# A change to a kernel

A Trainium2 kernel in raw Bass. Each change is traced through the code before it is run; then its result is given, and at the end why.

## The inputs

The reference program's inputs, by name, type and shape:

~~~text
x: float32 [4, 256, 128]
ctx_768: float32 [4, 512, 96]
L0_xattn_Wq: float32 [128, 512]
L0_xattn_Wk: float32 [96, 512]
L0_xattn_Wv: float32 [96, 512]
L0_xattn_Wo: float32 [512, 128]
L0_xattn_bo: float32 [128]
L0_ffn_w1: float32 [128, 512]
L0_ffn_b1: float32 [512]
L0_ffn_w2: float32 [512, 128]
L0_ffn_b2: float32 [128]
L1_xattn_Wq: float32 [128, 128]
L1_xattn_bq: float32 [128]
L1_xattn_Wk: float32 [96, 128]
L1_xattn_bk: float32 [128]
L1_xattn_Wv: float32 [96, 128]
L1_xattn_bv: float32 [128]
L1_xattn_W1: float32 [128, 256]
L1_xattn_b1: float32 [256]
L1_xattn_W2: float32 [256, 128]
L1_xattn_b2: float32 [128]
L1_ffn_Wg: float32 [128, 8]
L1_ffn_W1: float32 [8, 128, 512]
L1_ffn_W2: float32 [8, 512, 128]
L1_ffn_W3: float32 [8, 128, 512]
~~~

## The kernel

This version passes the check below. Parts that the changes do not touch are left out, as marked.

~~~python
from contextlib import ExitStack
import concourse.bass as bass
from concourse import mybir
ALU = mybir.AluOpType
ACT = mybir.ActivationFunctionType
F32 = mybir.dt.float32
F16 = mybir.dt.float16
I32 = mybir.dt.int32
AX_X = mybir.AxisListType.X
P = 128
B = 4
S = 256
T = 2
C = 512
CD = 96
KT = C // P
# ... lines 17 to 19 left out
FF = 4
E = 8
# ... lines 22 to 26 left out
SEL0 = 64
SEL1 = 96
VW = DH1 + 1
# ... lines 30 to 35 stand in the diff
        "ident": 3.46, "down0": 0.76, "q1_ln": 5.19, "q1_xn": 5.34, "q1_xT": 1.66, "q1": 9.34, "k1": 2.61,
        "bounce": 9.52, "sT": 0.08, "oT": (4.08, 0.82), "aT": (3.6, 0.93), "y0": (3.23, 1.35), "v0": (4.7, 1.22),
        "k0": (-3.25, 0.76), "q0_ln": -6.62, "q0_xn": -1.88, "q0_xT": -0.3, "q0": (0.99, 0.95), "v1": 0.3,
        "zeros": -0.77, "wipe": -3.06, "init": (1.9, 2.63), "stack": 2.57, "rows": 3.42},
# ... lines 40 to 48 left out
SHIFTED = {
# ... lines 50 to 114 left out
    (7, 'max'): (9.36, 1.6), (7, 'nodes'): 4.83, (7, 'oT'): (0.36, 2.23), (7, 'oT1'): (4.08, 0.44),
    (7, 'place'): 12.22, (7, 'q1'): 12.16, (7, 'q1_ln'): 10.64, (7, 'q1_xT'): 16.15, (7, 'q1_xn'): 1.87,
    (7, 'rank'): 10.22, (7, 'round'): 2.49, (7, 'route'): 19.43, (7, 'rows'): 0.8, (7, 'sT'): 3.64,
# ... lines 118 to 129 stand in the diff
        heads = H0 if it < B else H1
        if place >= heads:
            it, place = it + 1, place - heads
        placed.append((it, place, len(placed), step))
    first = [("init", 0), ("warm", 10), ("ln", "q0", 0), ("split_w", 0), ("cT", 0), ("warm", 6), ("xn", "q0", 0), ("k0", 0, 0), ("warm", 4), ("xT", "q0", 0), ("k0", 0, 1), ("k0", 0, 2), ("k0", 0, 3),
# ... lines 135 to 145 left out
    for it in range(2 * B):
# ... lines 147 to 149 left out
        def step(name, *what, n=0):
            place = SHIFTED.get((it, name), at[name])
# ... lines 152 to 220 left out
        if it == 2 * B - 2:
# ... lines 222 to 226 left out
            for q in range(GROUPS):
                step("gT", "gT", 0, q, n=q)
    order = [what for _, _, _, what in sorted(placed)]
# ... lines 230 to 238 stand in the diff
                ("xT", "q1", b), ("q1", b), ("y1", b), ("ln", "ex", b), ("xn", "ex", b), ("xT", "ex", b), ("logits", b)]
        at = [order.index(what) for what in turn]
        assert at == sorted(at), turn
    return order
# ... lines 243 to 253 left out
def build(nc, t, out):
    ctx = ExitStack()
    with ctx:
        def sb(name, shape, dt=F32):
            return ctx.enter_context(nc.sbuf_tensor(name, shape, dt))
        def sem(name):
            return ctx.enter_context(nc.semaphore(name))
        def sems(name, n):
            return [sem(f"{name}{i}") for i in range(n)]
        ident = sb("ident", [P, P])
        x_sb = sb("x_sb", [P, B * T, P])
        cT = sb("cT", [CD, 2, B * C], F16)
# ... lines 266 to 291 left out
        qS = sb("qS", [P, 2, H1, S], F16)
        kx = sb("kx", [P, 2, M0, C], F16)
        qx = sb("qx", [P, 2, M0, S], F16)
        v0 = sb("v0", [P, 2, KT, H0 * DH0])
        VR = VW * H1 + 32 - VW
        v1 = v0[:, 0, :, :].rearrange("p k n -> p (k n)")[:, 0:2 * KT * VR].rearrange("p (b k n) -> p b k n", b=2, k=KT)
        stage = v0[:, 1, 0:2, :]
        probs = sb("probs", [P, 8, KT * S])
        raw = probs[:, 0:2, :].rearrange("p a b -> p (a b)")[:, 0:B * KT * CD].rearrange("p (c d) -> p c d", d=CD)
        wc_in = probs[0:CD, 2:4, :].rearrange("p a b -> p (a b)")[:, 0:2 * H0 * DH0 + 2 * P]
        xn = sb("xn", [P, 2, T, P])
        xT = sb("xT", [P, 2, S])
        late = kS[:, 0, :, :].rearrange("p h n -> p (h n)").bitcast(F32)
        room = kx[:, :, :, :].rearrange("p s m n -> p (s m n)").bitcast(F32)
        at = [0]
        def part(n, dt=F32):
            n = -(-n * (2 if dt is F16 else 4) // 4)
            at[0] += n
            v = room[:, at[0] - n:at[0]]
            return v if dt is F32 else v.bitcast(dt)
        xe = qx[:, :, :, :].rearrange("p s m n -> p (s m n)").bitcast(F32).rearrange("p (t n) -> p t n", n=P)
# ... lines 313 to 321 left out
        osb = sb("osb", [P, 4, S])
# ... lines 323 to 327 left out
        lg = part(9 * NT * E).rearrange("p (i t e) -> p i t e", i=9, t=NT)
        mask = part(NT * E, F16).rearrange("p (t e) -> p t e", e=E)
        tiles_of = part(4 * E).rearrange("p (i e) -> p i e", e=E)
        turn = part(SLOTS)
# ... lines 332 to 344 stand in the diff
        fixed = [v.rearrange("p (i n) -> p i n", n=FF * S) for v in (
            kS[:, 1, :, :].rearrange("p h n -> p (h n)").bitcast(F32), region[:, 16384:24576].bitcast(F32))]
# ... lines 347 to 364 stand in the diff
        ld_x, ld_c = sems("ld_x", 2), sems("ld_c", 2)
        ld_wk0, ld_w0, ld_wc, ld_w1, ld_w2 = (sem(f"ld_{n}") for n in ("wk0", "w0", "wc", "w1", "w2"))
        wc_hi, wc_split, c_hi = sem("wc_hi"), sem("wc_split"), sem("c_hi")
        ld_stage = sems("ld_stage", 2)
        stage_free = sem("stage_free")
        stack_copied = sem("stack_copied")
        warm_set = sem("warm_set")
        const_pe, zero_kb, stack_init = sem("const_pe"), sem("zero_kb"), sem("stack_init")
        misc_full = sems("misc_full", 4)
        misc_free = sems("misc_free", 4)
        ln_var, ln_rstd, ln_xn = sem("ln_var"), sem("ln_rstd"), sem("ln_xn")
        k_hi, q_hi = sem("k_hi"), sem("q_hi")
        kA_landed, qA_landed = sems("kA_landed", 2), sems("qA_landed", 2)
        kB_landed, qB_landed = sem("kB_landed"), sem("qB_landed")
        kS_landed, qS_landed = sems("kS_landed", 2), sems("qS_landed", 2)
        k_bounced, q_bounced = sem("k_bounced"), sem("q_bounced")
        rows_set = sem("rows_set")
        sc_full, sc_free = sems("sc_full", 2), sems("sc_free", 2)
        sums_set = sem("sums_set")
        av_done, o_free = sem("av_done"), sem("o_free")
        f0b1_set, breaks, nodes, hidden = sem("f0b1_set"), sem("breaks"), sem("nodes"), sem("hidden")
        gate_dif, gate_exp, ex_kept = sem("gate_dif"), sem("gate_exp"), sem("ex_kept")
        mask_set, slots_set, experts_set = sem("mask_set"), sem("slots_set"), sem("experts_set")
        zeroed, sent, taken_hi = sem("zeroed"), sem("sent"), sem("taken_hi")
        ld_taken = sems("ld_taken", GROUPS)
        gu_full, sg_done, hp_done, hT_full, hh_done, hl_done = (sem(n) for n in ("gu_full", "sg_done", "hp_done", "hT_full", "hh_done", "hl_done"))
# ... lines 391 to 405 stand in the diff
                pe.wait_ge(misc_free[bank], use - 1)
            misc[key] = (bank, use)
            return p_misc[:, bank, :], misc_full[bank]
        def misc_wait(eng, key):
            bank, use = misc[key]
            eng.wait_ge(misc_full[bank], use)
            return p_misc[:, bank, :], misc_free[bank]
        def misc_done(eng, key):
            bank, use = misc[key]
            eng.wait_ge(misc_free[bank], use)
# ... lines 416 to 421 left out
        def _(pe):
            def transposes(key, parts):
                ps, full = misc_take(pe, key)
                at = 0
                for src in parts:
                    k, m = src.shape
                    last = pe.transpose(ps[0:m, at:at + k], src, ident[0:k, 0:k])
                    at += k
                last.then_inc(full, 1)
            def context(b):
# ... lines 432 to 436 left out
            def warm(n):
# ... lines 438 to 440 left out
            def keys0(b, m):
# ... lines 442 to 445 left out
                ps, full = misc_take(pe, ("k0", b, m))
                for i, (ws, cs) in enumerate(((0, 0), (1, 0), (0, 1))):
                    last = pe.matmul(ps, wc[:, ws, m * P:(m + 1) * P], cT[:, cs, b * C:(b + 1) * C], start=(i == 0), stop=(i == 2))
                last.then_inc(full, 1)
            def values0(b, kt):
                if b == 0 and kt == 0:
                    pe.wait_ge(wc_split, 2)
                ps, full = misc_take(pe, ("v0", b, kt))
                for i, (cs, ws) in enumerate(((0, 0), (0, 1), (1, 0))):
                    last = pe.matmul(ps, cT[:, cs, b * C + kt * P:b * C + (kt + 1) * P], wc[:, ws, H0 * DH0:2 * H0 * DH0],
                                     start=(i == 0), stop=(i == 2))
                last.then_inc(full, 1)
# ... lines 458 to 464 stand in the diff
                    pe.wait_ge(ld_w0, 16)
                misc_done(pe, ("xT", "q0", b))
                ps, full = misc_take(pe, ("q0", b, i))
# ... lines 468 to 470 left out
                last.then_inc(full, 1)
            def maxima(layer, b, h):
# ... lines 473 to 483 left out
                for i in range(T):
                    ps, full = misc_take(pe, ("max", layer, b, h, i))
                    pe.matmul(ps, q[:, i * P:(i + 1) * P], k, start=True, stop=True).then_inc(full, 1)
            def rows(layer, b, g):
# ... lines 488 to 491 left out
            def scores(layer, b, h):
# ... lines 493 to 593 left out
            def queries1(b):
                n = norms.index(("q1", b))
                misc_done(pe, ("xT", "q1", b))
                ps, full = misc_take(pe, ("q1", b))
# ... lines 598 to 606 left out
            def up1(b):
                misc_done(pe, ("aT1", b))
                ps, full = misc_take(pe, ("h1", b))
                for f in range(2):
                    last = pe.matmul(ps[:, f * S:(f + 1) * S], f1w1[:, f * P:(f + 1) * P], aT[:, 0:S], start=True, stop=True)
                last.then_inc(full, 1)
            def down1(b):
                misc_done(pe, ("h1", b))
                ps, full = misc_take(pe, ("y1", b))
# ... lines 616 to 619 left out
                last.then_inc(full, 1)
            def logits(b):
                n = norms.index(("ex", b))
                misc_done(pe, ("xT", "ex", b))
                ps, full = misc_take(pe, ("logits", b))
                for i in range(T):
                    last = pe.matmul(ps[:, i * E:(i + 1) * E], xT[:, n % 2, i * P:(i + 1) * P], wg[:, :], start=True, stop=True)
                last.then_inc(full, 1)
            def count(half):
                pe.wait_ge(mask_set, half + 1)
                if half == 0:
                    pe.wait_ge(consts_set, 1)
                ps, full = misc_take(pe, ("count", half))
                pe.matmul(ps[:, 0:NT * E], before[:, :], mask[:, :, :].rearrange("p i e -> p (i e)"), start=True, stop=False)
                for i in range(NT - 1):
                    n = NT - 1 - i
                    pe.matmul(ps[:, (i + 1) * E:NT * E], all_ones[:, :], mask[:, i, :].unsqueeze(1).broadcast_to([P, n, E]),
                              start=False, stop=(i == NT - 2))
                for i in range(NT):
                    last = pe.matmul(ps[:, NT * E:NT * E + E], all_ones[:, :], mask[:, i, :], start=(i == 0), stop=(i == NT - 1))
# ... lines 640 to 646 stand in the diff
                    pe.wait_ge(experts_set, half + 1)
                misc_done(pe, ("gT", half, j // 4))
                chosen[k] = pe.value_load(expert_id[0:1, half, j:j + 1], min_val=0, max_val=E - 1)
                if k == 0:
                    pe.wait_ge(stage_free, 3 * E)
                    ring["short"] = True
                    for i in range(2):
                        pe.wait_ge(misc_free[i], ring[i])
# ... lines 655 to 663 left out
            def hidden_t(k):
                pe.wait_ge(hp_done, k + 1)
                if k == 0:
                    pe.wait_ge(o_free, 6 * B)
                if k >= 2:
                    pe.wait_ge(hl_done, k - 1)
# ... lines 670 to 677 stand in the diff
                    pe.matmul(ps[:, 0:2 * P], hh[:, k % 2, 0, f * P:(f + 1) * P], w, start=(f == 0), stop=False)
                for f in range(FF):
                    w = ew2[:, bass.ds(chosen[k], 1), f, 0, :].rearrange("p e n -> p (e n)")
# ... lines 681 to 687 stand in the diff
            for kind, *at in order:
                if kind in steps:
                    steps[kind](*at)
        @block.vector
        def _(dve):
            chain = [0]
            def link(ins):
                chain[0] += 1
                ins.then_inc(dve_chain, 1)
                dve.wait_ge(dve_chain, chain[0])
# ... lines 698 to 708 left out
            def normed(kind, b):
                n = norms.index((kind, b))
                dve.wait_ge(ln_rstd, n + 1)
                if n >= 2:
                    misc_done(dve, ("xT", *norms[n - 2]))
# ... lines 714 to 720 stand in the diff
            def split_w(n):
                cols = slice(0, H0 * DH0) if n == 0 else slice(H0 * DH0, None)
                dve.wait_ge(wc_hi, n + 1)
                dve.tensor_tensor(wc[:, 1, cols], wc_in[:, cols], wc[:, 0, cols], ALU.subtract).then_inc(wc_split, 1)
            def context(b):
                dve.wait_ge(c_hi, b + 1)
                ps, free = misc_wait(dve, ("cT", b))
                cols = slice(b * C, (b + 1) * C)
                dve.tensor_tensor(cT[:, 1, cols], ps[0:CD, :], cT[:, 0, cols], ALU.subtract).then_inc(free, 1)
            def keys0(b, m):
                dve.wait_ge(k_hi, b * M0 + m + 1)
                ps, free = misc_wait(dve, ("k0", b, m))
                dve.tensor_tensor(kx[:, 1, m, :], ps, kx[:, 0, m, :], ALU.subtract).then_inc(free, 1)
            def queries0(b, i):
                dve.wait_ge(q_hi, b * 2 + i + 1)
                ps, free = misc_wait(dve, ("q0", b, i))
                dve.tensor_tensor(qx[:, 1, 2 * i:2 * i + 2, :].rearrange("p m n -> p (m n)"), ps,
                                  qx[:, 0, 2 * i:2 * i + 2, :].rearrange("p m n -> p (m n)"), ALU.subtract).then_inc(free, 1)
            def maxima(layer, b, h):
                for i in range(T):
                    ps, free = misc_wait(dve, ("max", layer, b, h, i))
                    dve.tensor_reduce(mx[:, b % 2, i, h:h + 1], ps, AX_X, ALU.max).then_inc(free, 1)
            def init(n):
# ... lines 744 to 747 left out
            def rows(layer, b, g):
                heads = slice(4 * g, 4 * g + 4)
                dst = qB[SEL0:SEL0 + 4, b % 2, heads, :] if layer == 0 else qS[SEL1:SEL1 + 4, b % 2, heads, :]
                misc_done(dve, ("rows", layer, b, g))
                dve.tensor_copy(dst, mrow[:, :].unsqueeze(1).broadcast_to([4, 4, S])).then_inc(rows_set, 1)
                dve.wait_ge(rows_set, group_number(layer, b, g) + 1)
            def sums_t(b):
                ps, free = misc_wait(dve, ("sT", b))
                dve.reciprocal(rden[:, :, 0:H0], ps.rearrange("p (i h r) -> p i h r", i=T, r=32)[:, :, :, 0]).then_inc(free, 1)
                misc_done(dve, ("sT", b))
            def heads_t(b, i):
                ps, free = misc_wait(dve, ("oT", b, i))
# ... lines 760 to 842 left out
                def wide(v):
                    return v.unsqueeze(2).broadcast_to([P, NT, E])
# ... lines 845 to 853 left out
            def compare(half):
                prob = lg[:, 3, :, :]
                for i in range(NT):
                    this = prob[:, i, :].unsqueeze(2).broadcast_to([P, E, E])
                    other = prob[:, i, :].unsqueeze(1).broadcast_to([P, E, E])
# ... lines 859 to 868 left out
            def best(half):
# ... lines 870 to 876 left out
            def place(half):
                tiles, first, end, part = (tiles_of[:, i, :] for i in range(4))
                pos, slotted, this, other = (lg[:, i, :, :] for i in (6, 7, 8, 1))
                high, both = slot[:, 1, :], slot[:, 2, :]
                def wide(v):
                    return v.unsqueeze(2).broadcast_to([P, NT, E])
                if half == 0:
                    dve.wait_ge(consts_set, 1)
                ps, free = misc_wait(dve, ("count", half))
# ... lines 886 to 889 left out
                dve.scalar_tensor_tensor(pos, first.unsqueeze(1).broadcast_to([P, NT, E]), float(P),
                                         ps[:, 0:NT * E].rearrange("p (i e) -> p i e", i=NT), ALU.mult, ALU.add).then_inc(free, 1)
                misc_done(dve, ("count", half))
                link(dve.scalar_tensor_tensor(slotted, pos, 1.0, mask[:, :, :], ALU.add, ALU.mult))
# ... lines 894 to 910 stand in the diff
                at = slice(4 * q * P, min(4 * q + 4, SLOTS) * P)
                dve.tensor_tensor(takenT[half][:, 1, at], ps[:, 0:at.stop - at.start], takenT[half][:, 0, at], ALU.subtract).then_inc(free, 1)
            def product(k):
# ... lines 914 to 916 left out
                dve.tensor_tensor(hp[:, k % 2, :], sg[:, k % 2, :], p_sc[:, k % 2, :], ALU.mult).then_inc(hp_done, 1)
            def low(k):
                dve.wait_ge(hh_done, k + 1)
                dve.tensor_tensor(hh[:, k % 2, 1, :], p_o[:, k % 2, :], hh[:, k % 2, 0, :], ALU.subtract).then_inc(hl_done, 1)
# ... lines 921 to 927 stand in the diff
                dve.wait_ge(picked[i], 16 * 2 * (half + 1))
                tokens = x_sb[:, half * NT + i, :]
                link(dve.scalar_tensor_tensor(tokens, picks[half][:, 0, i, :], share[:, half, 0, i:i + 1], tokens, ALU.mult, ALU.add))
                dve.scalar_tensor_tensor(tokens, picks[half][:, 1, i, :], share[:, half, 1, i:i + 1], tokens, ALU.mult, ALU.add).then_inc(mixed, 1)
            dve.memset(warm_in.bitcast(F32), 0.0).then_inc(warm_set, 1)
# ... lines 933 to 939 stand in the diff
        @block.scalar
        def _(act):
            def copy_out(dst, key, src=lambda ps: ps):
                ps, free = misc_wait(act, key)
                act.copy(dst, src(ps)).then_inc(free, 1)
            def split_w(n):
# ... lines 946 to 954 left out
            def context(b):
                ps, _free = misc_wait(act, ("cT", b))
                act.copy(cT[:, 0, b * C:(b + 1) * C], ps[0:CD, :]).then_inc(c_hi, 1)
            def keys0(b, m):
                if b and m == 0:
                    stacked(act, b)
                ps, _free = misc_wait(act, ("k0", b, m))
                act.copy(kx[:, 0, m, :], ps).then_inc(k_hi, 1)
            def values0(b, kt):
                copy_out(v0[:, b % 2, kt, :], ("v0", b, kt))
            def xt(kind, b):
                n = norms.index((kind, b))
                copy_out(xT[:, n % 2, :], ("xT", kind, b), lambda ps: ps[:, 0:S])
            def queries0(b, i):
                if b and i == 0:
                    stacked(act, b)
                ps, _free = misc_wait(act, ("q0", b, i))
                act.copy(qx[:, 0, 2 * i:2 * i + 2, :].rearrange("p m n -> p (m n)"), ps).then_inc(q_hi, 1)
            def rows(layer, b, g):
# ... lines 974 to 977 left out
            def softmax(layer, b, h):
# ... lines 979 to 1014 left out
            def keys1(b):
# ... lines 1016 to 1020 left out
                act.activation(kx[:, 0, 0, :], ps, ACT.Identity, bias=bk1[:, 0:1]).then_inc(k_hi, 1)
            def queries1(b):
# ... lines 1023 to 1026 left out
                ps, _free = misc_wait(act, ("q1", b))
                act.activation(qx[:, 0, 0, :], ps[:, 0:S], ACT.Identity, bias=bq1[:, 0:1]).then_inc(q_hi, 1)
            def heads_back1(b):
                copy_out(aT[:, 0:S], ("aT1", b), lambda ps: ps[:, 0:S])
            def up1(b):
                ps, free = misc_wait(act, ("h1", b))
                act.activation(ssb[:, 0, :], ps[:, 0:S], ACT.Relu, bias=f1b1[:, 0:1])
                act.activation(ssb[:, 1, :], ps[:, S:2 * S], ACT.Relu, bias=f1b1[:, 1:2]).then_inc(free, 1)
# ... lines 1035 to 1037 left out
            def taken_t(half, q):
                at = slice(4 * q * P, min(4 * q + 4, SLOTS) * P)
                ps, _free = misc_wait(act, ("gT", half, q))
# ... lines 1041 to 1043 left out
            def gated(k):
# ... lines 1045 to 1049 left out
                act.activation(sg[:, k % 2, :], p_misc[:, k % 2, :], ACT.Silu).then_inc(sg_done, 1)
            def high(k):
                act.wait_ge(hT_full, k + 1)
                if k >= 2:
                    misc_wait(act, ("ym", k - 2))
                act.copy(hh[:, k % 2, 0, :], p_o[:, k % 2, :]).then_inc(hh_done, 1)
            def result(k):
                ps, _free = misc_wait(act, ("ym", k))
# ... lines 1058 to 1064 stand in the diff
                if kind in steps:
                    steps[kind](*at)
        @block.gpsimd
        def _(pool):
            chain = [0]
            def link(ins):
                chain[0] += 1
                ins.then_inc(pool_chain, 1)
                pool.wait_ge(pool_chain, chain[0])
# ... lines 1074 to 1082 left out
            def init(n):
# ... lines 1084 to 1102 left out
            def sums(b, h):
# ... lines 1104 to 1109 left out
                tiles = [probs[:, h % 8, kt * S:(kt + 1) * S] for kt in range(KT)]
                link(pool.tensor_tensor(psums[:, h % 4, :], tiles[0], tiles[1], ALU.add))
                link(pool.tensor_tensor(psums[:, h % 4, :], psums[:, h % 4, :], tiles[2], ALU.add))
                pool.tensor_tensor(psums[:, h % 4, :], psums[:, h % 4, :], tiles[3], ALU.add).then_inc(sums_set, 1)
                pool.wait_ge(sums_set, u + 1)
# ... lines 1115 to 1134 stand in the diff
            def consts():
                pool.wait_ge(k_bounced, 32 * B)
                pool.memset(all_ones[:, :], 1.0)
# ... lines 1138 to 1142 left out
                last.then_inc(consts_set, 1)
            def split(c):
                w, e = (c % 2, c // 2) if c < 2 * E else (2, c - 2 * E)
                pool.wait_ge(ld_stage[c % 2], 16 * (c // 2 + 1))
                if w < 2:
                    high, low, whole = ew[w][:, e, 0, :], ew[w][:, e, 1, :], stage[:, c % 2, :]
                else:
                    high, low, whole = ew2[:, e, :, 0, :], ew2[:, e, :, 1, :], stage[:, c % 2, :].rearrange("p (f n) -> p f n", f=FF)
                link(pool.tensor_copy(high, whole))
                pool.tensor_tensor(low, whole, high, ALU.subtract).then_inc(stage_free, 1)
# ... lines 1153 to 1162 left out
            steps = {"ln": norm, "sum": sums, "init": init, "send": send, "consts": consts, "pick": pick, "split": split}
# ... lines 1164 to 1167 left out
        def _(sp):
# ... lines 1169 to 1181 left out
            sp.dma_start(x_sb[:, T:, :], t["x"][1:B].rearrange("b (i p) d -> p (b i) d", p=P)).then_inc(ld_x[1], 16)
            def stack0(b):
                def part(dst, src, i, low, landed):
                    sp.dma_start(dst[:, b % 2, i::2, :], src[64 * i:64 * i + 64, low, :, :]).then_inc(landed, 16)
# ... lines 1186 to 1200 left out
            def bounce(b):
# ... lines 1202 to 1206 left out
            def stack1(b):
# ... lines 1208 to 1211 left out
                for i in range(2):
                    heads = slice(8 * i, 8 * i + 8)
                    for scr, dst, landed in ((dk, kS, kS_landed), (dq, qS, qS_landed)):
# ... lines 1215 to 1221 stand in the diff
                misc_done(sp, ("z0", 1))
                sp.wait_ge(stack_init, 5)
                sp.dma_start(kS[3 * DH1:P, 1, :, :], kS[3 * DH1:P, 0, :, :]).then_inc(stack_copied, 16)
            experts = [t["L1_ffn_W1"], t["L1_ffn_W3"], t["L1_ffn_W2"].rearrange("e (f p) d -> e p f d", p=P)]
            def stage_in(c):
# ... lines 1227 to 1233 left out
                dst = stage[:, c % 2, :]
                if w == 2:
                    dst = dst.rearrange("p (f d) -> p f d", f=FF)
                sp.dma_start(dst, experts[w][e]).then_inc(ld_stage[c % 2], 16)
            def fetch(half):
                sp.wait_ge(sent, 16 * 2 * NT * (half + 1))
                if half == 0:
                    sp.wait_ge(sc_full[1], head_number(1, B - 1, 0))
                for q in range(GROUPS):
# ... lines 1243 to 1260 stand in the diff
                sp.dma_start(wo0[:, :, :], t["L0_xattn_Wo"].rearrange("(m p) n -> p m n", p=P)).then_inc(ld_w1, 16)
                sp.dma_start(f0w1[:, :], t["L0_ffn_w1"]).then_inc(ld_w1, 16)
# ... lines 1263 to 1266 left out
                for dst, src in ((wq1, "L1_xattn_Wq"), (f1w1, "L1_xattn_W1"),
                                 (wg, "L1_ffn_Wg"), (f1b1, "L1_xattn_b1"), (bq1, "L1_xattn_bq"), (bk1, "L1_xattn_bk")):
                    sp.dma_start(dst[:, :], t[src]).then_inc(ld_w2, 16)
# ... lines 1270 to 1280 stand in the diff
def kernel(**inputs):
    import numpy as _np
# ... lines 1283 to 1301 left out
~~~

## The check

Each version is built for the chip and then run in the instruction-level simulator with its race detector on. The run must end, and the outputs must be finite and agree with the reference within bounds. A version can fail by a data race, a semaphore race, a deadlock, NaN or inf, wrong values, a read of memory that it has not written, or a refusal by the build. The simulator fills memory that was never written with NaN and refuses most reads of bytes that still belong to an earlier tile.

## Change 1, to the kernel above

~~~diff
--- before.py
+++ after.py
@@ -30,6 +30,7 @@
 NT = B * T // 2
 SLOTS = 2 * NT + E - 1
 GROUPS = -(-SLOTS // 4)
+WIDE = P + 4
 PLACES = {
     0: {"max": (1.86, 0.79), "sum": -0.41, "av": (3.3, 0.77), "f_ln": -2.84, "f_xn": -2.17, "f_xT": 4.05,
         "up0": (1.6, 0.1), "round": 7.85, "floor": 1.73, "nodes": -2.0, "slope": 6.04, "interp": 1.03,
@@ -118,12 +119,14 @@
     (7, 'send'): 24.75, (7, 'shares'): 16.74, (7, 'slope'): 9.45, (7, 'split'): (-0.51, 1.6), (7, 'stack'): 4.54,
     (7, 'stage'): (1.81, 1.72), (7, 'up0'): (-2.99, 0.88), (7, 'v1'): 0.87, (7, 'y0'): (-2.38, 1.92),
     (7, 'y1'): 9.74}
+DIRECT = 23
 REST = [(0.12, 'oT1', 3, 0), (0.72, 'oT1', 3, 1), (1.17, 'aT1', 3), (1.4, 'h1', 3), (1.55, 'y1', 3),
         (1.93, 'ln', 'ex', 3), (2.05, 'xn', 'ex', 3), (3.06, 'xT', 'ex', 3), (3.27, 'logits', 3),
         (3.29, 'route', 1), (3.51, 'shares', 1), (3.63, 'compare', 1), (3.68, 'rank', 1), (4.61, 'best', 1),
         (4.79, 'count', 1), (4.84, 'place', 1), (5.44, 'send', 1), (8.85, 'fetch', 1), (13.62, 'gT', 1, 0),
         (13.86, 'gT', 1, 1), (17.72, 'gT', 1, 2), (18.76, 'gT', 1, 3), (19.42, 'pick', 0), (20.61, 'mix', 0, 0),
-        (21.99, 'mix', 0, 1), (26.65, 'mix', 0, 2), (31.47, 'mix', 0, 3)]
+        (21.99, 'mix', 0, 1), (24.65, 'mix', 0, 2), (26.9, 'mix', 0, 3), (0.3, 'iota'), (19.1, 'tags'),
+        (26.7, 'pick', 1), (28.8, 'mix', 1, 0), (30.3, 'mix', 1, 1), (31.8, 'mix', 1, 2), (33.2, 'mix', 1, 3)]
 def schedule():
     placed = []
     def put(it, place, *step):
@@ -230,9 +233,11 @@
     placed = []
     for k in range(2 * SLOTS):
         placed += [(k, ("gu", k)), (k + 1.3, ("hT", k)), (k + 2.6, ("dn", k))]
+        if k >= DIRECT:
+            placed += [(k - 3.8, ("oh", k)), (k + 3.5, ("add", k))]
     placed += [(at, tuple(what)) for at, *what in REST]
     order += [what for at, what in sorted(placed, key=lambda step: step[0])]
-    order += [("pick", 1)] + [("mix", 1, i) for i in range(NT)]
+    order += [("final", i) for i in range(2)]
     for b in range(B):
         turn = [("y0", b, 1), ("ln", "f", b), ("xn", "f", b), ("xT", "f", b), ("up0", b, 0), ("up0", b, 1), ("round", b), ("floor", b),
                 ("nodes", b), ("slope", b), ("interp", b), ("ident", b), ("down0", b), ("ln", "q1", b), ("xn", "q1", b),
@@ -332,13 +337,20 @@
         past = part(SLOTS * E).rearrange("p (t e) -> p t e", e=E)
         expert = part(SLOTS)
         slot = part(3 * NT).rearrange("p (i t) -> p i t", i=3)
-        taken, takenT0 = late[:, 0:SLOTS * P], late[:, SLOTS * P:2 * SLOTS * P].bitcast(F16)
-        taken = taken.rearrange("p (t n) -> p t n", n=P)
+        taken, takenT0 = late[:, 0:SLOTS * WIDE], late[:, SLOTS * WIDE:SLOTS * (WIDE + P)].bitcast(F16)
+        taken = taken.rearrange("p (t n) -> p t n", n=WIDE)
         before = part(P, F16)
         all_ones = part(P, F16)
         expert_id = part(2 * SLOTS).bitcast(I32).rearrange("p (i t) -> p i t", i=2)
         slot_id = part(4 * NT).bitcast(I32).rearrange("p (h s t) -> p h s t", h=2, s=2)
         share = part(4 * NT).rearrange("p (h s t) -> p h s t", h=2, s=2)
+        LATE = 2 * SLOTS - DIRECT
+        late_tiles = slice(SLOTS - LATE, SLOTS)
+        rows1 = part(NT * WIDE).rearrange("p (t n) -> p t n", n=WIDE)
+        iota = part(NT * P, F16)
+        late_slot, late_eq, late_dif, late_share = (part(LATE) for _ in range(4))
+        def expert_rows(i):
+            return xe[:, i, :] if i < NT else rows1[:, i - NT, 0:P]
         gs = sb("gs", [P, 4, NT])
         tri = sb("tri", [P, E, E])
         comb = sb("comb", [P, NT, E])
@@ -347,18 +359,21 @@
         warm_in = qx[:, 0, 0:2, :].rearrange("p m n -> p (m n)")
         psums = sb("psums", [P, 4, S])
         mrow = sb("mrow", [4, S], F16)
+        hot = [v[:, :, :].rearrange("p a n -> p (a n)").bitcast(F16).rearrange("p (i n) -> p i n", n=NT * P)[:, i, :]
+               for v in (psums, osb) for i in range(4)]
         sg = probs[:, 0, :].rearrange("p (a b) -> p a b", a=2)
         hp = probs[:, 1, :].rearrange("p (a b) -> p a b", a=2)
         hh = probs[:, 2, :].bitcast(F16).rearrange("p (b s n) -> p b s n", b=2, s=2)
         y_low = probs[:, 3, 0:2 * P].rearrange("p (b n) -> p b n", b=2)
         y_sb = probs[:, 3, 2 * P:6 * P].rearrange("p (b n) -> p b n", b=4)
+        y_parts = probs[:, 3, 6 * P:8 * P].bitcast(F16).rearrange("p (b s n) -> p b s n", b=2, s=2)
         picks = [probs[:, i, :].rearrange("p (s i n) -> p s i n", s=2, i=NT) for i in (4, 7)]
         takenT = [v.rearrange("p (s n) -> p s n", s=2)
                   for v in (takenT0, probs[:, 5:7, :].rearrange("p i n -> p (i n)")[:, 0:SLOTS * P].bitcast(F16))]
         p_sc = ctx.enter_context(nc.psum_tensor("p_sc", [P, 2, 512], F32))
         p_o = ctx.enter_context(nc.psum_tensor("p_o", [P, 2, 512], F32))
         p_misc = ctx.enter_context(nc.psum_tensor("p_misc", [P, 4, 512], F32))
-        d_in = [nc.dram_tensor(f"slots_in{i}", (SLOTS * P, P), F32).ap() for i in range(2)]
+        d_in = [nc.dram_tensor(f"slots_in{i}", (SLOTS * P, (P, WIDE)[i]), F32).ap() for i in range(2)]
         d_out = [nc.dram_tensor(f"slots_out{i}", (SLOTS * P, P), F32).ap() for i in range(2)]
         dk = nc.dram_tensor("k_scratch", (B, 3, P, C), F16).ap()
         dq = nc.dram_tensor("q_scratch", (B, 3, P, S), F16).ap()
@@ -391,15 +406,16 @@
         y_half, y_set = sem("y_half"), sem("y_set")
         y_kept, picked = sems("y_kept", 4), sems("picked", NT)
         consts_set = sem("consts_set")
+        hot_set, y_high, y_low_set, y_added, added = (sem(n) for n in ("hot_set", "y_high", "y_low_set", "y_added", "added"))
         mixed = sem("mixed")
         dve_chain, pool_chain = sem("dve_chain"), sem("pool_chain")
         stored = sem("stored")
         order = schedule()
         norms = [tuple(at) for kind, *at in order if kind == "ln"]
         misc = {}
-        ring = {"short": False, 0: 0, 1: 0, 2: 0, 3: 0}
+        ring = {"short": False, "direct": False, 0: 0, 1: 0, 2: 0, 3: 0}
         def misc_take(pe, key):
-            bank = len(misc) % 4 if not ring["short"] else 2 + len(misc) % 2
+            bank = len(misc) % 4 if not ring["short"] else 2 + len(misc) % 2 if not ring["direct"] else 2
             ring[bank] += 1
             use = ring[bank]
             if use > 1:
@@ -458,7 +474,7 @@
             def xt(kind, b):
                 n = norms.index((kind, b))
                 pe.wait_ge(ln_xn, n + 1)
-                transposes(("xT", kind, b), [xn[:, n % 2, i, :] if kind != "ex" else xe[:, b * T + i, :] for i in range(T)])
+                transposes(("xT", kind, b), [xn[:, n % 2, i, :] if kind != "ex" else expert_rows(b * T + i) for i in range(T)])
             def queries0(b, i):
                 n = norms.index(("q0", b))
                 if b == 0 and i == 0:
@@ -640,7 +656,7 @@
                 last.then_inc(full, 1)
             def taken_t(half, q):
                 pe.wait_ge(ld_taken[q], 16 * (half + 1))
-                transposes(("gT", half, q), [taken[:, t, :] for t in range(4 * q, min(4 * q + 4, SLOTS))])
+                transposes(("gT", half, q), [taken[:, t, 0:P] for t in range(4 * q, min(4 * q + 4, SLOTS))])
             def gate_up(k):
                 half, j = k // SLOTS, k % SLOTS
                 if j == 0:
@@ -670,8 +686,24 @@
                 for f in range(FF):
                     last = pe.transpose(p_o[:, k % 2, f * P:(f + 1) * P], hp[:, k % 2, f * P:(f + 1) * P], ident[:, :])
                 last.then_inc(hT_full, 1)
+            def numbers():
+                pe.wait_ge(consts_set, 1)
+                ps, full = misc_take(pe, ("iota",))
+                pe.matmul(ps[:, 0:P], all_ones[:, :], before[:, :], start=True, stop=True)
+                pe.matmul(ps[:, P:P + SLOTS], before[:, :], all_ones[:, 0:SLOTS], start=True, stop=True).then_inc(full, 1)
+            def add_direct(k):
+                pe.wait_ge(hot_set, k - DIRECT + 1)
+                pe.wait_ge(y_low_set, k - DIRECT + 1)
+                for i in range(NT):
+                    for s in range(2):
+                        last = pe.matmul(p_misc[:, 3, i * P:(i + 1) * P], hot[k - DIRECT][:, i * P:(i + 1) * P], y_parts[:, k % 2, s, :],
+                                         start=(k == DIRECT and i == s == 0), stop=(k == 2 * SLOTS - 1 and i == NT - 1 and s == 1))
+                last.then_inc(y_added, 1)
             def down(k):
                 pe.wait_ge(hl_done, k + 1)
+                if k == DIRECT:
+                    ring["direct"] = True
+                    pe.wait_ge(misc_free[3], ring[3])
                 ps, full = misc_take(pe, ("ym", k))
                 for f in range(FF):
                     w = ew2[:, bass.ds(chosen[k], 1), f, :, :].rearrange("p e s n -> p (e s n)")
@@ -681,7 +713,7 @@
                     last = pe.matmul(ps[:, 0:P], hh[:, k % 2, 1, f * P:(f + 1) * P], w, start=False, stop=(f == FF - 1))
                 last.then_inc(full, 1)
             chosen = {}
-            steps = {"count": count, "gT": taken_t, "hT": hidden_t, "warm": warm, "cT": context, "k0": keys0, "v0": values0, "xT": xt, "q0": queries0, "max": maxima, "rows": rows, "sc": scores,
+            steps = {"count": count, "iota": numbers, "add": add_direct, "gT": taken_t, "hT": hidden_t, "warm": warm, "cT": context, "k0": keys0, "v0": values0, "xT": xt, "q0": queries0, "max": maxima, "rows": rows, "sc": scores,
                      "av": attend, "sT": sums_t, "oT": heads_t, "aT": heads_back, "y0": project0, "up0": up0, "down0": down0,
                      "k1": keys1, "v1": values1, "q1": queries1, "oT1": heads_t1, "aT1": heads_back1, "h1": up1, "y1": down1,
                      "logits": logits, "gu": gate_up, "dn": down}
@@ -714,7 +746,7 @@
                 if kind == "ex" and b == 0:
                     dve.wait_ge(q_bounced, 32 * B)
                 for i in range(T):
-                    dst = xn[:, n % 2, i, :] if kind != "ex" else xe[:, b * T + i, :]
+                    dst = xn[:, n % 2, i, :] if kind != "ex" else expert_rows(b * T + i)
                     last = dve.tensor_scalar(dst, x_sb[:, b * T + i, :], meanvar[:, n % 2, i, 0:1],
                                              rstd[:, n % 2, i:i + 1], ALU.subtract, ALU.mult)
                 last.then_inc(ln_xn, 1)
@@ -894,17 +926,57 @@
                 dve.tensor_reduce(high, slotted, AX_X, ALU.max)
                 link(dve.tensor_reduce(both, slotted, AX_X, ALU.add))
                 link(dve.tensor_tensor(slot[:, 0, :], both, high, ALU.subtract))
-                dve.tensor_scalar(slot_id[:, half, :, :], slot[:, 0:2, :], 1.0, None, ALU.subtract).then_inc(slots_set, 1)
+                if half == 0:
+                    dve.tensor_scalar(slot_id[:, half, :, :], slot[:, 0:2, :], 1.0, None, ALU.subtract).then_inc(slots_set, 1)
+                else:
+                    dve.tensor_scalar(rows1[:, :, P + 3], slot[:, 0, :], 1.0, None, ALU.subtract)
+                    both_shares(half, slotted, high, this, other)
+                    link(dve.tensor_copy(rows1[:, :, P + 1:P + 3].rearrange("p t s -> p s t"), share[:, half, :, :]))
+                    dve.tensor_scalar(slot_id[:, half, :, :], slot[:, 0:2, :], 1.0, None, ALU.subtract).then_inc(slots_set, 1)
                 link(dve.tensor_tensor(end, first, tiles, ALU.add))
                 link(dve.tensor_tensor(past[:, :, :], turn[:, :].unsqueeze(2).broadcast_to([P, SLOTS, E]),
                                        end.unsqueeze(1).broadcast_to([P, SLOTS, E]), ALU.is_ge))
                 link(dve.tensor_reduce(expert[:, :], past[:, :, :], AX_X, ALU.add))
                 dve.tensor_scalar(expert_id[:, half, :], expert[:, :], E - 1.0, None, ALU.min).then_inc(experts_set, 1)
-                link(dve.tensor_tensor(this, slotted, wide(high), ALU.is_equal))
+                if half == 0:
+                    both_shares(half, slotted, high, this, other)
+            def both_shares(half, slotted, high, this, other):
+                link(dve.tensor_tensor(this, slotted, high.unsqueeze(2).broadcast_to([P, NT, E]), ALU.is_equal))
                 link(dve.tensor_tensor(this, this, comb[:, :, :], ALU.mult))
                 link(dve.tensor_tensor(other, comb[:, :, :], this, ALU.subtract))
                 dve.tensor_reduce(share[:, half, 0, :], other, AX_X, ALU.add)
                 link(dve.tensor_reduce(share[:, half, 1, :], this, AX_X, ALU.add))
+            def numbers():
+                dve.wait_ge(consts_set, 1)
+                ps, free = misc_wait(dve, ("iota",))
+                for i in range(NT):
+                    dve.tensor_scalar(iota[:, i * P:(i + 1) * P], ps[:, 0:P], float(i * P), None, ALU.add)
+                dve.scalar_tensor_tensor(rows1[:, :, P], turn[:, 0:NT], float(P), ps[:, P:P + NT], ALU.mult, ALU.add)
+                dve.scalar_tensor_tensor(late_slot[:, :], turn[:, late_tiles], float(P), ps[:, P:P + LATE], ALU.mult, ALU.add).then_inc(free, 1)
+                misc_done(dve, ("iota",))
+            def tags():
+                for q in range((SLOTS - LATE) // 4, GROUPS):
+                    dve.wait_ge(ld_taken[q], 16 * 2)
+                token, first, second, slot0 = (taken[:, late_tiles, P + i] for i in range(4))
+                dve.tensor_tensor(late_eq[:, :], slot0, late_slot[:, :], ALU.is_equal)
+                link(dve.tensor_tensor(late_dif[:, :], first, second, ALU.subtract))
+                link(dve.tensor_tensor(late_dif[:, :], late_eq[:, :], late_dif[:, :], ALU.mult))
+                link(dve.tensor_tensor(late_share[:, :], second, late_dif[:, :], ALU.add))
+            def one_hot(k):
+                t = k - SLOTS
+                dve.tensor_scalar(hot[k - DIRECT], iota[:, :], taken[:, t, P:P + 1], None, ALU.is_equal).then_inc(hot_set, 1)
+            def add_direct(k):
+                n = k - DIRECT
+                dve.wait_ge(y_high, n + 1)
+                dve.scalar_tensor_tensor(y_parts[:, k % 2, 1, :], y_sb[:, k % 4, :], late_share[:, n:n + 1], y_parts[:, k % 2, 0, :],
+                                         ALU.mult, ALU.subtract).then_inc(y_low_set, 1)
+            def final(i):
+                if i == 0:
+                    dve.wait_ge(mixed, 2 * NT)
+                    dve.wait_ge(y_added, LATE)
+                half_of = slice(NT + 2 * i, NT + 2 * i + 2)
+                dve.tensor_tensor(x_sb[:, half_of, :], x_sb[:, half_of, :],
+                                  p_misc[:, 3, 2 * i * P:2 * (i + 1) * P].rearrange("p (t n) -> p t n", n=P), ALU.add).then_inc(added, 1)
             def taken_t(half, q):
                 dve.wait_ge(taken_hi, half * GROUPS + q + 1)
                 ps, free = misc_wait(dve, ("gT", half, q))
@@ -921,7 +993,7 @@
             def result(k):
                 dve.wait_ge(y_half, k + 1)
                 if k >= 4:
-                    dve.wait_ge(y_kept[k % 4], 16 * (k // 4))
+                    dve.wait_ge(y_kept[k % 4], 16 * min(k // 4, (DIRECT + 3 - k % 4) // 4))
                 ps, free = misc_wait(dve, ("ym", k))
                 dve.tensor_tensor(y_sb[:, k % 4, :], ps[:, 0:P], y_low[:, k % 2, :], ALU.add).then_inc(free, 1)
             def mix(half, i):
@@ -933,7 +1005,7 @@
             steps = {"split_w": split_w, "cT": context, "ln": norm, "xn": normed, "k0": keys0, "q0": queries0, "init": init, "max": maxima, "rows": rows, "sT": sums_t, "oT": heads_t,
                      "y0": project0, "round": rounded, "floor": floor, "slope": slope, "interp": interp, "ident": identity, "down0": add0,
                      "k1": keys1, "v1": values1, "q1": queries1, "oT1": heads_t1, "y1": add1, "logits": logits, "route": route, "shares": shares, "compare": compare, "rank": rank,
-                     "best": best, "place": place, "gT": taken_t, "gu": product, "hT": low, "dn": result, "mix": mix}
+                     "best": best, "place": place, "iota": numbers, "tags": tags, "oh": one_hot, "add": add_direct, "final": final, "gT": taken_t, "gu": product, "hT": low, "dn": result, "mix": mix}
             for kind, *at in order:
                 if kind in steps:
                     steps[kind](*at)
@@ -1058,7 +1130,15 @@
                 if k >= 2:
                     misc_done(act, ("ym", k - 2))
                 act.copy(y_low[:, k % 2, :], ps[:, P:2 * P]).then_inc(y_half, 1)
-            steps = {"split_w": split_w, "cT": context, "k0": keys0, "v0": values0, "xT": xt, "q0": queries0, "rows": rows, "sc": softmax, "av": outputs,
+            def add_direct(k):
+                n = k - DIRECT
+                misc_done(act, ("ym", k))
+                if n == 0:
+                    act.wait_ge(hot_set, 1)
+                if n >= 2:
+                    act.wait_ge(y_added, n - 1)
+                act.activation(y_parts[:, k % 2, 0, :], y_sb[:, k % 4, :], ACT.Identity, scale=late_share[:, n:n + 1]).then_inc(y_high, 1)
+            steps = {"add": add_direct, "split_w": split_w, "cT": context, "k0": keys0, "v0": values0, "xT": xt, "q0": queries0, "rows": rows, "sc": softmax, "av": outputs,
                      "aT": heads_back, "up0": up0, "nodes": nodes_at, "k1": keys1, "q1": queries1, "aT1": heads_back1, "h1": up1,
                      "shares": shares, "gT": taken_t, "gu": gated, "hT": high, "dn": result}
             for kind, *at in order:
@@ -1115,20 +1195,20 @@
             def send(half):
                 pool.wait_ge(slots_set, half + 1)
                 if half == 0:
-                    pool.wait_ge(zeroed, 32)
+                    pool.wait_ge(zeroed, 48)
                 for i in range(NT):
                     if half or i:
                         pool.wait_ge(sent, 16 * 2 * (half * NT + i))
                     for s in range(2):
                         pool.indirect_dma_start(d_in[half], bass.IndirectOffsetOnAxis(ap=slot_id[:, half, s, i:i + 1], axis=0),
-                                                xe[:, half * NT + i, :], None).then_inc(sent, 16)
+                                                xe[:, i, :] if half == 0 else rows1[:, i, :], None).then_inc(sent, 16)
             def pick(half):
-                last = SLOTS * (half + 1)
+                last = (SLOTS, DIRECT)[half]
                 for s in range(4):
                     pool.wait_ge(y_kept[s], 16 * ((last + 3 - s) // 4))
                 for i in range(NT):
-                    if half == 0 and i:
-                        pool.wait_ge(picked[i - 1], 16 * 2)
+                    if i:
+                        pool.wait_ge(picked[i - 1], 16 * 2 * (half + 1))
                     for s in range(2):
                         pool.indirect_dma_start(picks[half][:, s, i, :], None, d_out[half],
                                                 bass.IndirectOffsetOnAxis(ap=slot_id[:, half, s, i:i + 1], axis=0)).then_inc(picked[i], 16)
@@ -1215,7 +1295,7 @@
                         if dst is qS and i == 0:
                             sp.wait_ge(q_bounced, 32 * (b + 1))
                             if b == 1:
-                                sp.wait_ge(zeroed, 32)
+                                sp.wait_ge(zeroed, 48)
                         view = scr[b].rearrange("s (d h) n -> (s d) h n", h=H1)
                         sp.dma_start(dst[0:3 * DH1, b % 2, heads, :], view[:, heads, :]).then_inc(landed[i], 16)
             def zeros():
@@ -1243,18 +1323,29 @@
                     if half == 1:
                         misc_done(sp, ("gT", 0, q))
                     tiles = slice(4 * q, min(4 * q + 4, SLOTS))
-                    sp.dma_start(taken[:, tiles, :], d_in[half].rearrange("(t p) n -> p t n", p=P)[:, tiles, :]).then_inc(ld_taken[q], 16)
+                    sp.dma_start(taken[:, tiles, 0:(P, WIDE)[half]],
+                                 d_in[half].rearrange("(t p) n -> p t n", p=P)[:, tiles, :]).then_inc(ld_taken[q], 16)
             def keep(k):
+                if k >= DIRECT:
+                    return
                 misc_done(sp, ("ym", k))
                 sp.dma_start(d_out[k // SLOTS].rearrange("(t p) n -> p t n", p=P)[:, k % SLOTS, :], y_sb[:, k % 4, :]).then_inc(y_kept[k % 4], 16)
+            def store_pair(i):
+                sp.wait_ge(added, i + 1)
+                half_of = slice(NT + 2 * i, NT + 2 * i + 2)
+                sp.dma_start(out.rearrange("b (i p) d -> p (b i) d", p=P)[:, half_of, :], x_sb[:, half_of, :]).then_inc(stored, 16)
             def store(half, i):
+                if half == 1:
+                    return
                 sp.wait_ge(mixed, half * NT + i + 1)
                 sp.dma_start(out.rearrange("b (i p) d -> p (b i) d", p=P)[:, half * NT + i, :], x_sb[:, half * NT + i, :]).then_inc(stored, 16)
             def wipe():
                 sp.wait_ge(stack_init, 4)
-                for half in range(2):
-                    sp.dma_start(d_in[half].rearrange("(t p) n -> p t n", p=P),
-                                 qS[:, 1, 0:SLOTS, :].bitcast(F32)).then_inc(zeroed, 16)
+                none = qS[:, 1, :, :].rearrange("p h n -> p (h n)").bitcast(F32)
+                for rows, wide in ((d_in[0], P), (d_in[1], WIDE), (d_out[1][(SLOTS - LATE) * P:SLOTS * P], P)):
+                    n = rows.shape[0] // P
+                    sp.dma_start(rows.rearrange("(t p) n -> p t n", p=P),
+                                 none[:, 0:n * wide].rearrange("p (t n) -> p t n", n=wide)).then_inc(zeroed, 16)
             def rest_of_weights(n):
                 if n != 1:
                     return
@@ -1270,11 +1361,11 @@
                 sp.dma_start(f1w2[:, :, :], t["L1_xattn_W2"].rearrange("(m p) n -> p m n", p=P)).then_inc(ld_w2, 16)
                 sp.dma_start(bv1[:, :], row(t["L1_xattn_bv"])).then_inc(ld_w2, 16)
                 sp.dma_start(f1b2[:, :], row(t["L1_xattn_b2"])).then_inc(ld_w2, 16)
-            steps = {"stack0": stack0, "zeros": zeros, "bounce": bounce, "stack1": stack1, "stage": stage_in, "init": rest_of_weights, "wipe": wipe, "fetch": fetch, "dn": keep, "mix": store}
+            steps = {"stack0": stack0, "zeros": zeros, "bounce": bounce, "stack1": stack1, "stage": stage_in, "init": rest_of_weights, "wipe": wipe, "fetch": fetch, "dn": keep, "mix": store, "final": store_pair}
             for kind, *at in order:
                 if kind in steps:
                     steps[kind](*at)
-            sp.wait_ge(stored, 16 * B * T)
+            sp.wait_ge(stored, 16 * (NT + 2))
 _INS = ['x', 'ctx_768', 'L0_xattn_Wq', 'L0_xattn_Wk', 'L0_xattn_Wv', 'L0_xattn_Wo', 'L0_xattn_bo', 'L0_ffn_w1', 'L0_ffn_b1',
         'L0_ffn_w2', 'L0_ffn_b2', 'L1_xattn_Wq', 'L1_xattn_bq', 'L1_xattn_Wk', 'L1_xattn_bk', 'L1_xattn_Wv', 'L1_xattn_bv',
         'L1_xattn_W1', 'L1_xattn_b1', 'L1_xattn_W2', 'L1_xattn_b2', 'L1_ffn_Wg', 'L1_ffn_W1', 'L1_ffn_W2', 'L1_ffn_W3']
~~~

### Trace

1. Diff in order:
   - `WIDE` = 132. `DIRECT` = 23. `REST` gains `iota`, `tags`, `pick 1` (26.7) and `mix 1`, and moves `mix 0,2`/`0,3` to 24.65/26.9.
   - The schedule gains `oh`, `add` and `final`.
   - `taken` tiles become 132 wide. New `room` parts are `rows1`, `iota`, `late_*`. `hot` lies over `psums`/`osb`, `y_parts` over `probs[:,3]`, and `d_in[1]` has 132 columns.
   - New semaphores are `hot_set`, `y_high`, `y_low_set`, `y_added`, `added`. The ring gains a "direct" state that uses bank 2 only.
   - PE gains `numbers` and `add_direct` (bank 3). DVE gains row tags, `both_shares`, `numbers`, `tags`, `one_hot`, `add_direct`, `final`. ACT gains `add_direct`.
   - Pool: `send` uses `rows1` and `pick(1)` waits for 23 tiles. SP: fetch width, `keep` stops at 23, three wipes, stores in pairs.

2. Constants: NT = 4, SLOTS = 15, GROUPS = 4, LATE = 7, `late_tiles` = 8..14. k=23 gives t=8, k=29 gives t=14. `hot` has 4+4 buffers of 512 fp16 and indices 0..6 are used.

3. Spaces. `late` has 16 heads × 512 fp16 = 4096 words (`stack1` moves two runs of 8 heads). 15·(132+128) = 3900, so it fits. `room` is 2·M0·512 fp16. `queries0` fills m 0..3, so M0 is at least 4, giving 2048 words. The parts are 512 (`cmp_`, in lines left out)+288+16+32+15+120+15+12+64+64+30+16+16 = 1200, plus 528+256+28 = 2012. They fit. `y_parts` occupies 768..1023 of 1024, beyond `y_sb`.

4. Wipe: does the source cover 1980 words? `none` has 16·256 fp16 = 2048 words. Head 15 is newly read; the init lines are left out, so its contents are not printed. Both waiters ask `zeroed` for 48 = 3·16, the full total. `d_out[1]` tiles 8..14 are zeroed and `keep` never writes them, so a pick of a late slot adds zero.

5. Are the numbers right? `all_ones` against `before` gives the column number if `before` is the strict triangle that `count` needs. The reverse product gives the partition number. `iota` reaches 511, exact in fp16. An empty slot has `slot0` = 0, which never equals a late slot of at least 1024, so its share is `second` = 0. Otherwise `late_share` is first or second as the slot matches. These are the intended values.

6. `place(1)`: `rows1[:, :, P + 3]` reads `slot[:, 0, :]` after its link. `both_shares` ends in a link before the copy of `share`. The `slots_set` increment comes later on the same FIFO engine. `send` thus sees all 132 columns, with column P written in `numbers`.

7. May `rows1` overwrite live `kx`? Of the waits on the bounces, `normed("ex", 2)` prints only the `q_bounced` wait at b = 0. `lg` sits in the same room and is written for earlier batches; its guarding lines are left out. Column P and `iota` follow `consts_set`, whose producer waits for `k_bounced` at 32·B. Nothing printed contradicts the order.

8. Bank 3: at `down(23)` PE does `pe.wait_ge(misc_free[3], ring[3])`, and later takes use bank 2. `add` 23 sits at 26.5, after `dn` 23 at 25.6. Only its first matmul has `start=True`; it clears the bits of the bank and the other column groups overwrite on first touch, then accumulate. `final` waits `y_added` = 7.

9. Does the add chain deadlock? PE order is gu 26, hT 25, add 23, dn 24. ACT add 23 needs `ym` 23 freed by DVE result 23, already earlier. DVE needs `y_high`; PE needs `y_low_set`. No cycle. For reuse at k=25, ACT waits `y_added` ≥ 1; at k=29, ≥ 5. Result 27 rewrites `y_sb[3]` after DVE's add 23, which waited for ACT's read.

10. `y_kept` counts: for k=27, min(6, 23//4) = 5, and tiles 3,7,11,15,19 are five. For k=28, min(7,6) = 6, tiles 0..20. `pick(1)` waits 6,6,6,5, totalling 23. Correct.

11. `hot` and `tags`: `tags` (19.1) waits groups 2 and 3 at 32 before `oh` 23 (19.2). ACT's `late_share` read follows `hot_set` ≥ 1. Earlier PE readers of `psums`/`osb` lie behind bank handshakes that DVE has passed.

12. `picked[i]` serves both halves: two DMAs of 16 for half 0, two for half 1. DVE `mix(0,i)` waits 32. Can half 1's increments meet that wait? Formerly `pick(1)` waited for all 30 tiles. Tile 29's keep needs DVE `result(29)`, after `mix(0,3)` at 26.65, so the wait had passed. Now `last = (SLOTS, DIRECT)[half]` asks only through tile 22. `result(22)` stands at 24.6, while `mix(0,2)` is at 24.65 and `mix(0,3)` at 26.9. That old order is gone for i = 2 and 3.

13. Does the Pool's own wait replace it? In half 0 it waits `picked[0]`, `[1]`, `[2]` at 32 before i = 1, 2, 3. So for i = 2, half 0 is complete before any half 1 increment: closed. For i = 3 no Pool instruction waits on `picked[3]` in half 0. In half 1 it waits `picked[0..2]` at 64, then issues two more DMAs onto `picked[3]`. Nothing has shown that the first two finished.

14. Does the queue order them? The Trainium skill's DMA page says two DMAs through the same engine are not ordered and nothing orders them across the 16 engines; it warns that two DMAs in flight sharing one semaphore can let a wait pass on the later one's increments. So `picked[3]` ≥ 32 may be met by a mixture of half 0 and half 1, and `mix(0,3)` may read `picks[0][:, :, 3, :]` before it lands. SP's `store(0,3)` does not hold Pool: `keep(22)` comes earlier on SP. No other Pool wait intervenes in the printed lines.

15. Remaining: `sent` is waited before every later pair; `mixed`, `added` and the final `stored` total of 16·6 agree with their increments (4 half-0 stores plus 2 pairs).

16. Weighing: arithmetic, spaces and the bank 3 accumulation hold. The surviving fault is the unordered reuse of `picked[3]` across halves. Typical timing likely lands half 0 long before, so values would come out right, but a detector that follows ordering should report the wait. The forecast is a semaphore race, with a pass possible if same-queue completions count as ordered.

Verdict before the run: it fails with a semaphore race (chance of passing: 38 in 100).

### Result

The version passed the check.

## Why change 1 passed

A near version failed with a data race:

~~~text
RaceCondition: Single-core race (core 0)
READ(x_sb) without proper synchronization with prior op WRITE(x_sb) which is DVE instruction #702, but this READ is only synchronized with DVE instructions through #701.
[cut]
~~~

From that version to this one:

~~~diff
--- before.py
+++ after.py
@@ -973,4 +973,5 @@
             def final(i):
                 if i == 0:
+                    dve.wait_ge(mixed, 2 * NT)
                     dve.wait_ge(y_added, LATE)
                 half_of = slice(NT + 2 * i, NT + 2 * i + 2)
~~~

The place most easily broken is the end of the Vector queue. `mix` links its first `scalar_tensor_tensor`; its second, which also writes `tokens` in `x_sb`, only does `.then_inc(mixed, 1)`. In `REST`, `mix 1,3` (33.2) is the last step before `final`, so `final` reads `x_sb` right after an unwaited write. Eight mixes give `mixed` = 8, and `dve.wait_ge(mixed, 2 * NT)` asks for 8, so every such write has finished.

The near version lacks only that line. Its message names a READ of `x_sb` against DVE write #702, synchronized through #701. Likely #701 is the linked operation of `mix(1, 3)`, #702 its second, and the reader `final(1)`, which covers tile 7. The rule, from the message and the Trainium skill's Vector engine page, is that program order and the DRAIN do not make a same-engine read after write safe.

The reuse of `picked[3]` also holds. Before its half 1 DMAs, Pool waits `picked[2]` at 64. Those completions follow half 0's `picked[3]` DMAs on the one SWDGE queue. By the skill's DMA page all 16 engines post, and each increment lands only after every earlier write of its engine. Applying this here is inference; no chip was run.

The trace in hindsight. Step 14 went wrong. Step 13 had quoted the deciding wait, `picked[0..2]` at 64, then concluded "Nothing has shown that the first two finished". Step 14 took the rule about a DMA that reads an earlier DMA's output and applied it to completion increments. It did not check what a full later count proves on SWDGE: all 16 engines post, and each post is strongly ordered behind that engine's earlier writes. `pool.wait_ge(picked[i - 1], 16 * 2 * (half + 1))` with i = 3, half = 1 therefore covers half 0's `picked[3]` pair. The passing version keeps those lines, and they are no fault there.

Step 12 misread the old order: 26.65 was `mix 0,2`; `mix 0,3` stood at 31.47, still before `dn` 29 at 31.6.

Step 15 counted `mixed` without asking what orders `final` after the unlinked write in `mix`, which is the line the near run turns on.

To carry over. When a new step reads what the same Vector queue has just written, look for a wait or an explicit drain that covers that write. When a DMA semaphore is reused on the SWDGE queue, check whether a full wait on a later DMA already covers the earlier ones before calling it a race.
